# A change to a kernel

A Trainium2 kernel in raw Bass. Each change is traced through the code before it is run; then its result is given, and at the end why.

## The inputs

From the reference program:

~~~python
kernel_name = 'mk_xattn_ffn_d4_seqx_r8_e91ff7'
~~~

The reference program's inputs, by name, type and shape:

~~~text
x: float32 [128, 64, 128]
ctx_1024: float32 [128, 64, 128]
mask_Bx1xSxS2_if1: int32 [128, 1, 64, 64]
mask_Bx1x1xS2_bk0: bool [128, 1, 1, 64]
mask_Bx1xSxS2_ik1: int32 [128, 1, 64, 64]
mask_BxSxS2_ik1: int32 [128, 64, 64]
L0_xattn_W_q: float32 [128, 128]
L0_xattn_b_q: float32 [128]
L0_xattn_W_k: float32 [128, 128]
L0_xattn_b_k: float32 [128]
L0_xattn_W_v: float32 [128, 128]
L0_xattn_b_v: float32 [128]
L0_xattn_W_o: float32 [128, 128]
L0_xattn_b_o: float32 [128]
L0_ffn_gate_w: float32 [128, 8]
L0_ffn_gate_b: float32 [8]
L0_ffn_expert_w: float32 [8, 128, 128]
L0_ffn_expert_b: float32 [8, 128]
L1_xattn_Wq: float32 [128, 128]
L1_xattn_Wk: float32 [128, 128]
L1_xattn_Wv: float32 [128, 128]
L1_xattn_Wo: float32 [128, 128]
L1_xattn_rel_bias: float32 [16, 32]
L1_ffn_gate_w: float32 [2, 128]
L1_ffn_w1: float32 [2, 128, 512]
L1_ffn_b1: float32 [2, 512]
L1_ffn_w2: float32 [2, 512, 128]
L1_ffn_b2: float32 [2, 128]
L1_ffn_sw1: float32 [128, 512]
L1_ffn_sb1: float32 [512]
L1_ffn_sw2: float32 [512, 128]
L1_ffn_sb2: float32 [128]
L2_xattn_Wq: float32 [128, 128]
L2_xattn_bq: float32 [128]
L2_xattn_Wk: float32 [128, 128]
L2_xattn_bk: float32 [128]
L2_xattn_Wv: float32 [128, 128]
L2_xattn_bv: float32 [128]
L2_xattn_Wo: float32 [128, 128]
L2_xattn_bo: float32 [128]
L2_ffn_router_w: float32 [7, 128]
L2_ffn_routing_bias: float32 [7]
L2_ffn_sw1: float32 [352, 128]
L2_ffn_sw2: float32 [128, 352]
L2_ffn_sw3: float32 [352, 128]
L2_ffn_ew1: float32 [7, 352, 128]
L2_ffn_ew2: float32 [7, 128, 352]
L2_ffn_ew3: float32 [7, 352, 128]
L3_xattn_gamma: float32 [128]
L3_xattn_beta: float32 [128]
L3_ffn_Wq: float32 [4, 128, 128]
L3_ffn_bq: float32 [4, 128]
L3_ffn_Wk: float32 [4, 128, 128]
L3_ffn_bk: float32 [4, 128]
L3_ffn_Wv: float32 [4, 128, 128]
L3_ffn_bv: float32 [4, 128]
L3_ffn_Wg1: float32 [128, 128]
L3_ffn_bg1: float32 [128]
L3_ffn_Wg2: float32 [128, 4]
L3_ffn_bg2: float32 [4]
L3_ffn_Wo: float32 [128, 128]
L3_ffn_bo: float32 [128]
~~~

## The kernel

This version passes the check below. Parts that the changes do not touch are left out, as marked.

~~~python
from contextlib import ExitStack
import math
import numpy as np
import concourse.bass as bass
from concourse import mybir
ALU = mybir.AluOpType
ACT = mybir.ActivationFunctionType
AX = mybir.AxisListType
F32 = mybir.dt.float32
F32R = mybir.dt.float32r
BF16 = mybir.dt.bfloat16
I32 = mybir.dt.int32
U8 = mybir.dt.uint8
P = 128
S = 64
B2 = 2
H = 16
DH = P // H
RING = 4
EPS = 1e-5
MASKED = -(2.0 ** 100)
def wait(eng, sem, n, last=None):
    if isinstance(n, int):
        if last is not None:
            n = min(n, last)
        if n <= 0:
            return
    eng.wait_ge(sem, n)
# ... lines 29 to 51 left out
    c.sb = lambda name, shape, dt=F32: ctx.enter_context(nc.sbuf_tensor(name, shape, dt))
# ... lines 53 to 121 left out
def layernorm_scales(c, name, sems):
    with ExitStack() as ctx:
# ... lines 124 to 129 left out
        def _(dve):
# ... lines 131 to 134 left out
            dve.scalar_tensor_tensor(out=diff, in0=diff, scalar=P / 4.0, in1=diff,
                                     op0=ALU.mult, op1=ALU.mult).then_inc(step, 1)
# ... lines 137 to 139 left out
            dve.tensor_scalar(var, var, 1.0 / P, EPS, ALU.mult, ALU.add).then_inc(var_made, 1)
            dve.wait_ge(root_made, 1)
            dve.reciprocal(c.rstd[:, :], diff).then_inc(step, 1)
            dve.wait_ge(step, 6)
            dve.scalar_tensor_tensor(out=c.nmr[:, :], in0=mean, scalar=-0.5, in1=c.rstd[:, :],
                                     op0=ALU.mult, op1=ALU.mult).then_inc(step, 1)
# ... lines 146 to 150 left out
def attention(c, name, sems, w, linear=False, mask=None, key_mask=False, rel=None, scale=1.0,
              ctxT=None, q_bias=None, k_bias=None, v_bias_col=None, v_bias_row=None, out_bias=None,
# ... lines 153 to 156 left out
    masked = mask is not None
    with ExitStack() as ctx:
        sb = lambda n, shape, dt=F32: ctx.enter_context(nc.sbuf_tensor(f"{name}_{n}", shape, dt))
        pb = lambda n, shape: ctx.enter_context(nc.psum_tensor(f"{name}_{n}", shape, F32))
        sem = lambda n: sems(f"{name}_{n}")
        xhat = sb("xhat", [P, RING, NE, P])
        xT = sb("xT", [P, RING, NE, P])
        ctx_sb = None if moe else sb("ctxT", [P, RING, P])
        still = sb("still", [P, RING, P])
        flat = sb("flat", [P, RING, P])
        wide = sb("wide", [P, RING, B2, 4, S])
        Pr = sb("probs", [P, 2, H, S])
# ... lines 169 to 176 stand in the diff
            M_raw = sb("mask_raw", [P, RING, S], U8 if key_mask else I32)
            if linear:
                keep = sb("keep", [P, RING, S])
                fill = sb("fill", [P, RING, S])
# ... lines 181 to 187 stand in the diff
        psOY = pb("OY", [P, 512])
        ctx_loaded = [] if moe else [sem(f"ctx_loaded{r}") for r in range(RING)]
        mask_loaded = [sem(f"mask_loaded{r}") for r in range(RING)] if masked else []
        xn_made = sem("xn_made") if moe else None
        if linear:
            v_part, v_part_made = sb("v_part", [P, H, DH]), sem("v_part_made")
        xhat_made, xT_done, xT_kept = sem("xhat_made"), sem("xT_done"), sem("xT_kept")
        qk_done, qk_kept, v_done, v_kept = sem("qk_done"), sem("qk_kept"), sem("v_done"), sem("v_kept")
        wide_made, mask_made, s_rows, s_done = sem("wide_made"), sem("mask_made"), sem("s_rows"), sem("s_done")
        max_made, less_made, p_made = sem("max_made"), sem("less_made"), sem("p_made")
        pt0_done, pt1_done, pt0_kept, pt1_kept = sem("pt0_done"), sem("pt1_done"), sem("pt0_kept"), sem("pt1_kept")
        o_done, rden_made, on_made = sem("o_done"), sem("rden_made"), sem("on_made")
        oT_done, oT_kept, y_done = sem("oT_done"), sem("oT_kept"), sem("y_done")
        x_based, x_summed, stats_made, zeroed = sem("x_based"), sem("x_summed"), sem("stats_made"), sem("zeroed")
        def at(i, r, lag):
            u = i - lag
            if not isinstance(u, int) or 0 <= u < NT:
                yield u, (r - lag) % RING
# ... lines 206 to 209 left out
        def _(sp):
            def step(i, r):
                for u, s in at(i, r, 0):
                    if not moe:
                        wait(sp, v_done, u - 3)
                        sp.dma_start(ctx_sb[:, s, :], ctxT[:, bass.ds(u * P, P)]).then_inc(ctx_loaded[s], 16)
                    if masked:
                        wait(sp, mask_made, u - 3)
                        if key_mask:
                            for b in range(B2):
                                sp.dma_start(M_raw[S * b:S * b + S, s, :],
                                             mask[bass.ds(u * B2 + b, 1), :].broadcast_to([S, S])
                                             ).then_inc(mask_loaded[s], 16)
                        else:
                            sp.dma_start(M_raw[:, s, :], mask[bass.ds(u * P, P), :]).then_inc(mask_loaded[s], 16)
            if not moe or masked:
# ... lines 226 to 241 stand in the diff
                for u, s in at(i, r, 3):
                    wait(pool, qk_kept, u + 1)
                    wait(pool, s_done, u - 3)
                    pool.tensor_tensor(
                        wide[:, s],
                        flat[:, s, :].rearrange("p (b n) -> p b n", b=B2).unsqueeze(2).broadcast_to([P, B2, 4, S]),
                        c.head_of_row[:, :].unsqueeze(1).unsqueeze(3).broadcast_to([P, B2, 4, S]),
                        ALU.mult).then_inc(wide_made, 1)
            run_steps(pool, NT, DEPTH, RING, step)
        @block.tensor
        def _(pe):
            def step(i, r):
                for u, s in at(i, r, 4):
# ... lines 255 to 268 left out
                    for order, g in enumerate((0, 2, 1, 3)):
                        if order >= 2:
                            pe.wait_ge(s_rows, 2 * u + order - 1)
                        for b in range(B2):
                            mm = pe.matmul(psS[S * b:S * b + S, 256 * g:256 * g + 256],
                                           still[32 * g:32 * g + 32, s, S * b:S * b + S],
                                           wide[32 * g:32 * g + 32, s, b].rearrange("p j n -> p (j n)"),
                                           start=order < 2 and (linear or not masked), stop=True,
                                           skip_group_check=True)
                        if order < 2:
                            mm.then_inc(s_rows, 1)
                    mm.then_inc(s_done, 1)
# ... lines 281 to 287 stand in the diff
                                src = xT[:, s, e, :] if moe else ctx_sb[:, s, :]
                                mm = pe.matmul(o, src[:, b * S:b * S + S],
                                               w["v"][:, e, :].rearrange("k (g h d) -> k g h d", g=8, h=2)[:, :, h, :],
                                               start=b == 0 and e == 0, stop=e == NE - 1, skip_group_check=True)
                    mm.then_inc(v_done, 1)
                for u, s in at(i, r, 1):
                    wait(pe, xhat_made, u + 1)
                    wait(pe, xT_kept, u)
                    for e in range(NE):
                        mm = pe.transpose(psT[:, P * e:P * e + P], xhat[:, s, e, :], c.ident[:, :])
                    mm.then_inc(xT_done, 1)
                for u, s in at(i, r, 7):
# ... lines 300 to 306 stand in the diff
                        for gj in range(4 * half, 4 * half + 4):
                            mm = pe.transpose(psPT[:, P * gj:P * gj + P],
                                              Pr[:, s % 2, 2 * gj:2 * gj + 2, :].rearrange("p h k -> p (h k)"),
                                              c.ident[:, :])
                        mm.then_inc(done, 1)
                for u, s in at(i, r, 2):
                    wait(pe, xT_kept, u + 1)
                    wait(pe, qk_kept, u)
                    wait(pe, v_kept, u - 1)
                    if not moe:
                        wait(pe, ctx_loaded[s], turns(u, s, 16))
                    for o, key in ((0, "q"), (P, "k")):
                        for e in range(NE):
                            src = ctx_sb[:, s, :] if key == "k" and not moe else xT[:, s, e, :]
# ... lines 321 to 332 stand in the diff
                    wait(pe, pt1_kept, u + 1)
                    for b in range(B2):
                        for gj in range(8):
                            mm = pe.matmul(psO[S * b:S * b + S, 18 * gj:18 * gj + 18],
                                           PT[:, s % 2, gj, S * b:S * b + S],
                                           Vb[:, s, b, gj].rearrange("p h d -> p (h d)"),
                                           start=gj == 0, stop=True, skip_group_check=True)
                    mm.then_inc(o_done, 1)
            run_steps(pe, NT, DEPTH, RING, step)
        @block.scalar
        def _(act):
            act.wait_ge(zeroed, 3)
            def step(i, r):
# ... lines 346 to 352 stand in the diff
                    last.then_inc(v_kept, 1)
                for u, s in at(i, r, 1):
                    wait(act, xT_done, u + 1)
                    wait(act, v_done if moe else qk_done, u - 3)
                    act.activation(xT[:, s].rearrange("p e n -> p (e n)"), psT[:, 0:P * NE], ACT.Copy
                                   ).then_inc(xT_kept, 1)
                for u, s in at(i, r, 7):
                    wait(act, oT_done, u + 1)
                    wait(act, y_done, u - 3)
                    if moe:
                        for b in range(B2):
                            last = act.activation(oT[:, s, S * b:S * b + S], psOY[:, S * b:S * b + S], ACT.Identity,
                                                  bias=moe["v_bias"][:, bass.ds(B2 * u + b, 1)])
                        last.then_inc(oT_kept, 1)
                    elif v_bias_col is not None:
# ... lines 368 to 374 stand in the diff
                                   ).then_inc(pt0_kept, 1)
                for u, s in at(i, r, 2):
# ... lines 377 to 383 stand in the diff
                            act.activation(qd[:, s, cols], psQKV[:, cols], ACT.Identity, scale=scale,
                                           bias=moe["q_bias"][:, bass.ds(B2 * u + b, 1)])
                            last = act.activation(kd[:, s, cols], psQKV[:, P + S * b:P + S * b + S], ACT.Identity,
                                                  bias=moe["k_bias"][:, bass.ds(B2 * u + b, 1)])
                        last.then_inc(qk_kept, 1)
                    elif q_bias is not None:
                        act.activation(qd[:, s, :], psQKV[:, 0:P], ACT.Identity, scale=scale, bias=q_bias)
                        act.activation(kd[:, s, :], psQKV[:, P:2 * P], ACT.Identity, bias=k_bias).then_inc(qk_kept, 1)
                    else:
                        act.activation(qd[:, s, :], psQKV[:, 0:P], ACT.Copy)
                        act.activation(kd[:, s, :], psQKV[:, P:2 * P], ACT.Copy).then_inc(qk_kept, 1)
                if not linear:
                    for u, s in at(i, r, 4):
                        wait(act, less_made, u + 1)
                        wait(act, pt1_done, u - 1)
                        act.activation(Pr[:, s % 2].rearrange("p h n -> p (h n)"),
                                       less[:, s % 2].rearrange("p h n -> p (h n)"), ACT.Exp).then_inc(p_made, 1)
            run_steps(act, NT, DEPTH, RING, step)
        @block.vector
        def _(dve):
            def step(i, r):
                for u, s in at(i, r, 4):
                    wait(dve, s_done, u + 1)
                    S3 = psS[:, :].rearrange("p (h k) -> p h k", k=S)
                    if linear:
                        wait(dve, mask_made, u + 1)
                        wait(dve, p_made, u - 1)
                        dve.tensor_tensor(less[:, s % 2], S3, keep[:, s, :].unsqueeze(1).broadcast_to([P, H, S]),
                                          ALU.mult).then_inc(less_made, 1)
                    else:
                        dve.tensor_reduce(mx[:, s, :], S3, AX.X, ALU.max).then_inc(max_made, 1)
                        wait(dve, max_made, u + 1)
                        wait(dve, p_made, u - 1)
                        dve.tensor_tensor(less[:, s % 2], S3, mx[:, s, :].unsqueeze(2).broadcast_to([P, H, S]),
                                          ALU.subtract).then_inc(less_made, 1)
                for u, s in at(i, r, 0):
                    wait(dve, xT_done, u - 3)
                    if moe:
                        dve.tensor_scalar(moe["xn"][:, s, :], c.x[:, u, :], c.rstd[:, bass.ds(u, 1)],
                                          c.nmr[:, bass.ds(u, 1)], ALU.mult, ALU.add).then_inc(xn_made, 1)
                        wait(dve, xn_made, u + 1)
                        for e in range(NE):
                            last = dve.tensor_scalar(xhat[:, s, e, :], moe["xn"][:, s, :],
                                                     moe["w_tok"][:, u, e:e + 1], None, ALU.mult)
                        last.then_inc(xhat_made, 1)
                    else:
                        dve.tensor_scalar(xhat[:, s, 0, :], c.x[:, u, :], c.rstd[:, bass.ds(u, 1)],
                                          c.nmr[:, bass.ds(u, 1)], ALU.mult, ALU.add).then_inc(xhat_made, 1)
# ... lines 432 to 434 left out
                if masked:
                    for u, s in at(i, r, 2):
                        wait(dve, mask_loaded[s], turns(u, s, 32 if key_mask else 16))
                        if linear:
                            wait(dve, p_made, u - 3)
                            dve.tensor_scalar(keep[:, s], M_raw[:, s], 0.0, None, ALU.not_equal)
                            dve.tensor_scalar(fill[:, s], M_raw[:, s], 0.0, 1e-9, ALU.is_equal, ALU.mult
                                              ).then_inc(mask_made, 1)
                        else:
# ... lines 444 to 454 stand in the diff
                        wait(dve, x_based, u + 1)
# ... lines 456 to 480 stand in the diff
    nc = c.nc
    with ExitStack() as ctx:
        staged = [ctx.enter_context(nc.sbuf_tensor(f"{name}_staged{i}", shape, F32))
                  for i, (shape, _, _, _) in enumerate(parts)]
        load_weights(c, [(pick(t), src) for t, (_, loads, _, _) in zip(staged, parts) for pick, src in loads],
                     lambda n: sems(f"{name}_{n}"))
        block = ctx.enter_context(nc.Block())
        hi_made, lo_made = sems(name + "_hi"), sems(name + "_lo")
        @block.scalar
        def _(act):
            for t, (shape, _, hi, lo) in zip(staged, parts):
                act.activation(hi, t[tuple(slice(None) for _ in shape)], ACT.Copy).then_inc(hi_made, 1)
        @block.vector
        def _(dve):
            for i, (t, (shape, _, hi, lo)) in enumerate(zip(staged, parts)):
                dve.wait_ge(hi_made, i + 1)
                dve.tensor_tensor(lo, t[tuple(slice(None) for _ in shape)], hi, ALU.subtract).then_inc(lo_made, 1)
            dve.wait_ge(lo_made, len(parts))
# ... lines 499 to 504 left out
class Front:
    def __init__(self, c, name, ctx, sems):
        nc = c.nc
        self.c = c
        self.xhat = ctx.enter_context(nc.sbuf_tensor(name + "_xhat", [P, 2, GT, P], F32))
        self.xh = ctx.enter_context(nc.sbuf_tensor(name + "_xh", [P, 2, N4], F32R))
        self.xl = ctx.enter_context(nc.sbuf_tensor(name + "_xl", [P, 2, N4], F32R))
        self.psT = ctx.enter_context(nc.psum_tensor(name + "_psT", [P, N4], F32))
        self.xhat_made, self.xT_done = sems(name + "_xhat_made"), sems(name + "_xT_done")
        self.hi_made, self.lo_made = sems(name + "_xh_made"), sems(name + "_xl_made")
    def vector_norm(self, dve, u, s):
        wait(dve, self.xT_done, u - 1)
        for k in range(GT):
            t = u * GT + k
            last = dve.tensor_scalar(self.xhat[:, s, k, :], self.c.x[:, t, :], self.c.rstd[:, bass.ds(t, 1)],
                                     self.c.nmr[:, bass.ds(t, 1)], ALU.mult, ALU.add)
        last.then_inc(self.xhat_made, 1)
    def tensor_transpose(self, pe, u, s):
        wait(pe, self.xhat_made, u + 1)
        wait(pe, self.lo_made, u)
        for k in range(GT):
            last = pe.transpose(self.psT[:, P * k:P * k + P], self.xhat[:, s, k, :], self.c.ident[:, :])
        last.then_inc(self.xT_done, 1)
# ... lines 528 to 534 left out
    def at(i, r, lag):
        u = i - lag
        if not isinstance(u, int) or 0 <= u < NG:
            yield u, (r - lag) % 2
    return at
def gate_logits(c, name, sems, gate, bias, E):
    nc, NG = c.nc, c.NT // GT
    with ExitStack() as ctx:
        f = Front(c, name, ctx, sems)
        lT = ctx.enter_context(nc.sbuf_tensor(name + "_logitsT", [P, 2, N4], F32))
        psL = ctx.enter_context(nc.psum_tensor(name + "_psL", [P, N4], F32))
        psG = ctx.enter_context(nc.psum_tensor(name + "_psG", [P, N4], F32))
# ... lines 547 to 549 left out
        at = steps_of(NG)
# ... lines 551 to 603 left out
def soft_moe(c, name, sems, ew_hi, ew_lo, eb_blocks, E=8, THRESHOLD=0.1, HALF=4):
# ... lines 605 to 630 left out
    with ExitStack() as ctx:
        f = Front(c, name, ctx, sems)
        wq = ctx.enter_context(nc.sbuf_tensor(name + "_w4", [P, 2, GT * E], F32))
        wT = ctx.enter_context(nc.sbuf_tensor(name + "_w4T", [GT * E, 2, P], F32))
        psE = ctx.enter_context(nc.psum_tensor(name + "_psE", [P, 2, E * P], F32))
        psW = ctx.enter_context(nc.psum_tensor(name + "_psW", [P, N4], F32))
        psB = ctx.enter_context(nc.psum_tensor(name + "_psB", [P, N4], F32))
        wq_made, wT_done, wT_kept = sems(name + "_w4_made"), sems(name + "_w4T_done"), sems(name + "_w4T_kept")
        bias_done, bias_summed = sems(name + "_bias_done"), sems(name + "_bias_summed")
        parts = ctx.enter_context(nc.sbuf_tensor(name + "_parts", [P, 2, HALF, P], F32))
# ... lines 641 to 645 left out
        at = steps_of(NG)
# ... lines 647 to 680 left out
        def _(act):
            def step(i, r):
                for k in range(GT):
                    for u, s in at(i, r, 1):
# ... lines 685 to 687 left out
                        for j in range(HALF):
                            e = SUMS + j
                            last = act.activation(parts[:, k % 2, j, :], psE[:, k % 2, P * e:P * e + P], ACT.Copy,
                                                  scale=c.logits[:, t, e:e + 1])
# ... lines 692 to 753 left out
def routed_relu(c, name, sems, gd, w1, b1, w2, out_bias, HC=4):
    nc, NT, NG = c.nc, c.NT, c.NT // GT
    UNITS = 3 * HC
    with ExitStack() as ctx:
        f = Front(c, name, ctx, sems)
        sb = lambda n, shape, dt=F32: ctx.enter_context(nc.sbuf_tensor(f"{name}_{n}", shape, dt))
        pb = lambda n, shape: ctx.enter_context(nc.psum_tensor(f"{name}_{n}", shape, F32))
        sem = lambda n: sems(f"{name}_{n}")
        eh, el = sb("eh", [P, 2, 2, N4], F32R), sb("el", [P, 2, 2, N4], F32R)
# ... lines 763 to 765 left out
        psD, psH, psY, psO = pb("D", [P, N4]), pb("H", [P, 2, N4]), pb("Y", [P, 2, N4]), pb("O", [P, N4])
# ... lines 767 to 769 left out
        used, y_done, y_kept, o_done = sem("used"), sem("y_done"), sem("y_kept"), sem("o_done")
        based, summed, stats_made, split0 = sem("based"), sem("summed"), sem("stats"), sem("split0")
        block = ctx.enter_context(nc.Block())
        at = steps_of(NG)
# ... lines 774 to 781 left out
        def _(pe):
            def second(u, s, q):
# ... lines 784 to 786 left out
                mm = products(pe, psY[:, s, :], w2[0][:, q, :], w2[1][:, q, :], hh[:, q % 3, :], hl[:, q % 3, :],
                              first=q == 0, last=q == UNITS - 1)
                mm.then_inc(used, 1)
            def step(i, r):
                for q in range(UNITS):
# ... lines 792 to 801 stand in the diff
                            second(u, s, q - 3)
                    for u, s in at(i, r, 2):
                        if q < 3:
                            second(u, s, q + UNITS - 3)
                        if q == 4:
                            wait(pe, y_kept, u + 1)
                            wait(pe, summed, u * GT)
                            for k in range(GT):
                                mm = pe.transpose(psO[:, P * k:P * k + P], ysb[:, s, P * k:P * k + P],
                                                  c.ident[:, :])
                            mm.then_inc(o_done, 1)
# ... lines 813 to 819 stand in the diff
            run_steps(pe, NG, 2, 2, step)
        @block.scalar
        def _(act):
            def step(i, r):
                for q in range(UNITS):
                    for u, s in at(i, r, 1):
# ... lines 826 to 829 left out
                        act.activation(h[:, q % 3, :], psH[:, q % 2, :], ACT.Relu, bias=b1[:, q:q + 1]
                                       ).then_inc(h_kept, 1)
                    for u, s in at(i, r, 2):
                        if q == 2:
                            wait(act, used, u * UNITS + UNITS)
                            wait(act, o_done, u - 1)
                            act.activation(ysb[:, s, :], psY[:, s, :], ACT.Copy).then_inc(y_kept, 1)
# ... lines 837 to 854 left out
        def _(dve):
            def step(i, r):
                for q in range(UNITS):
# ... lines 858 to 866 left out
                    for u, s in at(i, r, 2):
# ... lines 868 to 871 left out
                        if q == 5:
                            wait(dve, based, u + 1)
                            wait(dve, o_done, u + 1)
                            for k in range(GT):
                                t = u * GT + k
                                dve.tensor_tensor(c.x[:, t, :], psO[:, P * k:P * k + P], c.x[:, t, :], ALU.add
# ... lines 878 to 883 left out
                    for u, s in at(i, r, 0):
                        if q == 3:
                            f.vector_norm(dve, u, s)
# ... lines 887 to 903 stand in the diff
            dve.wait_ge(stats_made, NT)
def route_tokens(c, name, sems, r, E):
    nc, NT = c.nc, c.NT
    NR = r.groups
    MOST = -(-NT * P // N4)
    with ExitStack() as ctx:
        sb = lambda n, shape, dt=F32: ctx.enter_context(nc.sbuf_tensor(f"{name}_{n}", shape, dt))
# ... lines 911 to 914 left out
        before, one = sb("before", [P, P], BF16), sb("one", [P, P], BF16)
# ... lines 916 to 926 left out
        hot_made, counted, normed, zeroed = sem("hot_made"), sem("counted"), sem("normed"), sem("zeroed")
# ... lines 928 to 946 left out
        def _(sp):
            sp.wait_ge(const, 1)
            for g in range(NR):
                sp.dma_start(r.sorted_x[g * N4:g * N4 + N4, :].rearrange("(t p) d -> p t d", p=P),
                             zero[:, :].rearrange("p (t d) -> p t d", d=P)).then_inc(zeroed, 16)
            sp.wait_ge(zeroed, 16 * NR)
        @block.scalar
        def _(act):
            act.wait_ge(clipped, 1)
            act.activation(L, L, ACT.Sigmoid).then_inc(sig, 1)
            with act.Fori(0, NT) as t:
                act.activation(r.xhat[:, t, :], c.x[:, t, :], ACT.Identity, bias=c.nmr[:, bass.ds(t, 1)],
                               scale=c.rstd[:, bass.ds(t, 1)]).then_inc(normed, 1)
# ... lines 960 to 1021 left out
        sb = lambda n, shape, dt=F32: ctx.enter_context(nc.sbuf_tensor(f"{name}_{n}", shape, dt))
        pb = lambda n, shape: ctx.enter_context(nc.psum_tensor(f"{name}_{n}", shape, F32))
# ... lines 1024 to 1028 left out
        psA, psG, psY, psO = pb("A", [P, 2, N4]), pb("G", [P, 2, N4]), pb("Y", [P, 2, N4]), pb("O", [P, N4])
        a_done, a_kept, h_made = sem("a_done"), sem("a_kept"), sem("h_made")
        hh_made, hl_made, used = sem("hh_made"), sem("hl_made"), sem("used")
        y_kept, o_done, o_kept = sem("y_kept"), sem("o_done"), sem("o_kept")
# ... lines 1033 to 1044 left out
        at = steps_of(NG)
# ... lines 1046 to 1254 left out
        bias = ctx.enter_context(nc.sbuf_tensor(name + "_bias", [P, H, S], F32))
# ... lines 1256 to 1296 left out
            kT, v = sb("ctxT", [P, RING, P]), sb("ctx", [P, RING, P])
# ... lines 1298 to 1306 left out
            zeroed, xhat_made, xT_done, xT_kept = sem("zeroed"), sem("xhat_made"), sem("xT_done"), sem("xT_kept")
            mb_made, s_done, scored, max_made = sem("mb_made"), sem("s_done"), sem("scored"), sem("max_made")
            p_made, pT_done, pT_kept, o_done = sem("p_made"), sem("pT_done"), sem("pT_kept"), sem("o_done")
            den_made, o_kept, stats_made = sem("den_made"), sem("o_kept"), sem("stats")
            block = ctx.enter_context(nc.Block())
            def at(i, r, lag):
                u = i - lag
                if not isinstance(u, int) or 0 <= u < NT:
                    yield u, (r - lag) % RING
# ... lines 1316 to 1442 left out
def mixture_gates(c, name, sems, wg1, bg1, wg2, bg2, bias_w, scratch, moe, scale, E=4, TOP_K=2):
    nc, NT = c.nc, c.NT
    NB = B2 * NT
    with ExitStack() as ctx:
        sb = lambda n, shape, dt=F32: ctx.enter_context(nc.sbuf_tensor(f"{name}_{n}", shape, dt))
        pb = lambda n, shape: ctx.enter_context(nc.psum_tensor(f"{name}_{n}", shape, F32))
# ... lines 1449 to 1562 left out
def program(nc, a, out, NT, stages):
    with ExitStack() as outer:
# ... lines 1565 to 1577 left out
        SC = DH ** -0.5
        def stage(name):
            ctx = ExitStack()
            parts = []
            def sb(n, shape, dt=F32):
                return ctx.enter_context(nc.sbuf_tensor(f"{name}_w_{n}", shape, dt))
# ... lines 1584 to 1613 left out
        if "L0f" in stages:
            free_semaphores()
            ctx, sb, take, parts = stage("L0f")
            with ctx:
# ... lines 1618 to 1620 left out
                eh, el = sb("ew_hi", [P, E * P], F32R), sb("ew_lo", [P, E * P], F32R)
# ... lines 1622 to 1640 left out
                soft_moe(c, "L0f", sems, eh, el, eb[:, :, :].rearrange("p t n -> p (t n)"))
        if "L1a" in stages:
            free_semaphores()
            ctx, sb, take, parts = stage("L1a")
            with ctx:
# ... lines 1646 to 1649 left out
                relative_bias(c, "L1a_rel", sems, a["L1_xattn_rel_bias"],
                              nc.dram_tensor("rel_scratch", [H, 2 * S], F32, kind="Internal").ap(), rel)
                layernorm_scales(c, "L1a", sems)
                attention(c, "L1a", sems, w, mask=a["mask1"], key_mask=True, rel=rel, ctxT=a["ctx_T"])
        if "L1f" in stages:
            free_semaphores()
            ctx, sb, take, parts = stage("L1f")
            with ctx:
                HID = a["L1_ffn_w1"].shape[2]
                HC = HID // P
                U = 3 * HC
                w1h, w1l = sb("w1_hi", [P, 3 * HID], F32R), sb("w1_lo", [P, 3 * HID], F32R)
                w2h, w2l = sb("w2_hi", [P, U, P], F32R), sb("w2_lo", [P, U, P], F32R)
# ... lines 1663 to 1669 stand in the diff
                g = take("gate", [P, 2], a["L1_ffn_gate_w"])
                load_weights(c, parts, lambda n: sems("L1f_" + n))
                with ExitStack() as pctx:
                    gd = pctx.enter_context(nc.sbuf_tensor("L1f_gd", [P, 1], F32))
# ... lines 1674 to 1676 left out
                    def _(dve):
                        run = chain(dve, done)
                        run(dve.tensor_tensor(ob[0][:, :], ob[0][:, :], ob[1][:, :], ALU.add))
                        run(dve.tensor_tensor(ob[0][:, :], ob[0][:, :], ob[2][:, :], ALU.add))
                        run(dve.tensor_tensor(gd[:, :], g[:, 1:2], g[:, 0:1], ALU.subtract))
                        run(dve.tensor_copy(gdh[:, :], gd[:, 0:1].broadcast_to([P, P])))
# ... lines 1683 to 1694 stand in the diff
                routed_relu(c, "L1f", sems, (gdh[:, :], gdl[:, :]), (w1h, w1l), b1, (w2h, w2l), ob[0][:, :], HC)
        if "L2a" in stages:
            free_semaphores()
            ctx, sb, take, parts = stage("L2a")
            with ctx:
                w = projections(take, "L2_xattn_W{}")
                bq, bk = (take(f"b{n}", [P, 1], column(a[f"L2_xattn_b{n}"])) for n in "qk")
                bv = take("bv", [P, P], everywhere(a["L2_xattn_bv"]))
                bo = take("bo", [P, P], everywhere(a["L2_xattn_bo"]))
                bqs = sb("bq_scaled", [P, 1])
# ... lines 1705 to 1711 stand in the diff
            ctx, sb, take, parts = stage("L2f")
            with ctx:
                E = a["L2_ffn_router_w"].shape[1]
                IP = a["L2_ffn_w"].shape[1] // 3
# ... lines 1716 to 1735 left out
        if "L3a" in stages:
            free_semaphores()
            ctx, sb, take, parts = stage("L3a")
            with ctx:
# ... lines 1740 to 1742 left out
                context_attention(c, "L3a", sems, a["ctx"], a["ctx_T"], a["mask3"], gamma[:, :], beta[:, :],
                                  P ** -0.5)
        if "L3f" in stages:
            free_semaphores()
            ctx, sb, take, parts = stage("L3f")
            with ctx:
# ... lines 1749 to 1763 left out
                mixture_gates(c, "L3f_gate", sems, wg1[:, :], bg1[:, :], wg2[:, :], bg2[0:B2 * NT, :], bias_w,
                              nc.dram_tensor("gate_scratch", [P, E], F32, kind="Internal").ap(), moe, SC)
                attention(c, "L3f", sems, w, moe=moe, scale=SC, out_bias=bo[:, :])
        store_x(c, out, sems)
def layout(inp):
    T = np.ascontiguousarray
    d = {}
    d["x"] = inp["x"].reshape(-1, P)
    d["ctx"] = inp["ctx_1024"].reshape(-1, P)
# ... lines 1773 to 1779 stand in the diff
            v = inp[n]
            if n.startswith(("L1_xattn_W", "L2_xattn_W")) or n in ("L2_ffn_router_w", "L1_ffn_gate_w"):
                v = T(v.T)
            if not n.startswith(("L2_ffn_ew", "L2_ffn_sw")):
                d[n] = v
    I = inp["L2_ffn_sw1"].shape[0]
    IC = -(-I // P)
    rows = []
    for w1, w3, w2 in [*zip(inp["L2_ffn_ew1"], inp["L2_ffn_ew3"], inp["L2_ffn_ew2"]),
                       (inp["L2_ffn_sw1"], inp["L2_ffn_sw3"], inp["L2_ffn_sw2"])]:
        up = [np.pad(w.T, ((0, 0), (0, IC * P - I))) for w in (w1, w3)]
# ... lines 1791 to 1806 left out
~~~

## The check

Each version is built for the chip and then run in the instruction-level simulator with its race detector on. The run must end, and the outputs must be finite and agree with the reference within bounds. A version can fail by a data race, a semaphore race, a deadlock, NaN or inf, wrong values, a read of memory that it has not written, or a refusal by the build. The simulator fills memory that was never written with NaN and refuses most reads of bytes that still belong to an earlier tile.

## Change 1, to the kernel above

~~~diff
--- before.py
+++ after.py
@@ -169,8 +169,11 @@
         On = sb("On", [P, RING, P])
         oT = sb("oT", [P, RING, P])
         less = sb("less_max", [P, 2, H, S])
-        PT = sb("probs_T", [P, 2, 8, P])
-        Vb = sb("Vblk", [P, RING, B2, 8, 2, DH + 1])
+        if linear:
+            Vn = sb("V", [P, RING, H, DH + 1])
+        else:
+            PT = sb("probs_T", [P, 2, 8, P])
+            Vb = sb("Vblk", [P, RING, B2, 8, 2, DH + 1])
         mx = sb("mx", [P, RING, H])
         rden = sb("rden", [P, RING, H])
         if masked:
@@ -181,7 +184,7 @@
             else:
                 Mb = sb("mask_bias", [P, RING, S], BF16)
         psS = pb("S", [P, 1024])
-        psPT = pb("PT", [P, 1024])
+        psPT = None if linear else pb("PT", [P, 1024])
         psT = pb("T", [P, 512])
         psQKV = pb("QKV", [P, 512])
         psO = pb("O", [P, 512])
@@ -226,16 +229,19 @@
                 run_steps(sp, NT, DEPTH, RING, step)
         @block.gpsimd
         def _(pool):
-            pool.memset(Vb[:, :, :, :, :, :], 0.0).then_inc(zeroed, 1)
-            pool.wait_ge(zeroed, 1)
-            pool.memset(Vb[0:S, :, :, :, 0, DH:DH + 1], 1.0).then_inc(zeroed, 1)
-            pool.memset(Vb[S:P, :, :, :, 1, DH:DH + 1], 1.0).then_inc(zeroed, 1)
+            if linear:
+                pool.memset(Vn[:, :, :, DH:DH + 1], 1.0).then_inc(zeroed, 3)
+            else:
+                pool.memset(Vb[:, :, :, :, :, :], 0.0).then_inc(zeroed, 1)
+                pool.wait_ge(zeroed, 1)
+                pool.memset(Vb[0:S, :, :, :, 0, DH:DH + 1], 1.0).then_inc(zeroed, 1)
+                pool.memset(Vb[S:P, :, :, :, 1, DH:DH + 1], 1.0).then_inc(zeroed, 1)
             pool.wait_ge(zeroed, 3)
             def step(i, r):
                 if linear:
                     for u, s in at(i, r, 4):
                         wait(pool, less_made, u + 1)
-                        wait(pool, pt1_done, u - 1)
+                        wait(pool, o_done, u - 1)
                         pool.tensor_tensor(Pr[:, s % 2], less[:, s % 2],
                                            fill[:, s, :].unsqueeze(1).broadcast_to([P, H, S]), ALU.add
                                            ).then_inc(p_made, 1)
@@ -281,7 +287,10 @@
                 for u, s in at(i, r, 4):
                     wait(pe, qk_kept, u + 2, NT)
                     wait(pe, v_kept, u)
-                    for b in range(B2):
+                    if linear:
+                        mm = pe.matmul(psQKV[:, 2 * P:3 * P], ctx_sb[:, s, :], w["v"][:, 0, :],
+                                       start=True, stop=True, skip_group_check=True)
+                    for b in range(0 if linear else B2):
                         for h in range(2):
                             o = psQKV[S * h:S * h + S, 256 + S * b:256 + S * b + S].rearrange("p (g d) -> p g d", d=DH)
                             for e in range(NE):
@@ -300,7 +309,7 @@
                     wait(pe, on_made, u + 1)
                     wait(pe, x_summed, u - 1)
                     pe.transpose(psOY[:, 0:P], On[:, s, :], c.ident[:, :]).then_inc(oT_done, 1)
-                for u, s in at(i, r, 5):
+                for u, s in at(i, r, 5) if not linear else ():
                     wait(pe, p_made, u + 1)
                     for half, (kept, done) in enumerate(((pt0_kept, pt0_done), (pt1_kept, pt1_done))):
                         wait(pe, kept, u)
@@ -321,12 +330,23 @@
                             mm = pe.matmul(psQKV[:, o:o + P], w[key][:, e, :], src,
                                            start=o == 0 and e == 0, stop=e == NE - 1, skip_group_check=True)
                     mm.then_inc(qk_done, 1)
+                for u, s in at(i, r, 5) if linear else ():
+                    wait(pe, on_made, u)
+                    wait(pe, v_kept, u + 1)
+                    wait(pe, p_made, u + 1)
                 for u, s in at(i, r, 8):
                     wait(pe, oT_kept, u + 2, NT)
                     wait(pe, x_summed, u)
                     pe.matmul(psOY[:, P:2 * P], oT[:, s, :], w["o"][:, :], start=True, stop=True
                               ).then_inc(y_done, 1)
-                for u, s in at(i, r, 6):
+                for u, s in at(i, r, 5) if linear else ():
+                    for h in range(H):
+                        for b in range(B2):
+                            rows = slice(S * b, S * b + S)
+                            mm = pe.matmul(psO[rows, (DH + 1) * h:(DH + 1) * (h + 1)], Pr[rows, s % 2, h, :],
+                                           Vn[rows, s, h, :], start=h == 0, stop=True, skip_group_check=True)
+                    mm.then_inc(o_done, 1)
+                for u, s in at(i, r, 6) if not linear else ():
                     wait(pe, on_made, u)
                     wait(pe, v_kept, u + 1)
                     wait(pe, pt0_kept, u + 1)
@@ -346,7 +366,10 @@
                 for u, s in at(i, r, 4):
                     wait(act, v_done, u + 1)
                     wait(act, o_done, u - 3)
-                    for h in range(2):
+                    if linear:
+                        last = act.activation(Vn[:, s, :, 0:DH],
+                                              psQKV[:, 2 * P:3 * P].rearrange("p (h d) -> p h d", d=DH), ACT.Copy)
+                    for h in range(0 if linear else 2):
                         last = act.activation(
                             Vb[S * h:S * h + S, s, :, :, h, 0:DH],
                             psQKV[S * h:S * h + S, 256:384].rearrange("p (b g d) -> p b g d", b=B2, g=8), ACT.Copy)
@@ -368,7 +391,7 @@
                         act.activation(oT[:, s, :], psOY[:, 0:P], ACT.Identity, bias=v_bias_col).then_inc(oT_kept, 1)
                     else:
                         act.activation(oT[:, s, :], psOY[:, 0:P], ACT.Copy).then_inc(oT_kept, 1)
-                for u, s in at(i, r, 5):
+                for u, s in at(i, r, 5) if not linear else ():
                     wait(act, pt0_done, u + 1)
                     wait(act, o_done, u - 1)
                     act.activation(PT[:, s % 2, 0:4, :].rearrange("p g n -> p (g n)"), psPT[:, 0:512], ACT.Copy
@@ -377,7 +400,7 @@
                     wait(act, qk_done, u + 1)
                     wait(act, s_done, u - 3)
                     wait(act, wide_made, u - 3)
-                    qd, kd = still, flat
+                    qd, kd = (flat, still) if linear else (still, flat)
                     if moe:
                         for b in range(B2):
                             cols = slice(S * b, S * b + S)
@@ -444,11 +467,33 @@
                             wait(dve, s_done, u - 3)
                             dve.tensor_scalar(Mb[:, s], M_raw[:, s], 0.0, MASKED, ALU.is_equal, ALU.mult
                                               ).then_inc(mask_made, 1)
-                for u, s in at(i, r, 5):
+                for u, s in at(i, r, 5) if not linear else ():
                     wait(dve, pt1_done, u + 1)
                     wait(dve, o_done, u - 1)
                     dve.tensor_copy(PT[:, s % 2, 4:8, :].rearrange("p g n -> p (g n)"), psPT[:, 512:1024]
                                     ).then_inc(pt1_kept, 1)
+                def normalised_output():
+                    for u, s in at(i, r, 6):
+                        wait(dve, o_done, u + 1)
+                        wait(dve, oT_done, u - 3)
+                        Ov = psO[:, 0:144].rearrange("p (h d) -> p h d", d=DH + 1)
+                        if linear:
+                            dve.tensor_copy(rden[:, s, :].unsqueeze(2), Ov[:, :, DH:DH + 1]).then_inc(rden_made, 1)
+                            wait(dve, rden_made, u + 1)
+                            dve.tensor_tensor(v_part[:, :, :], rden[:, s, :].unsqueeze(2).broadcast_to([P, H, DH]),
+                                              v_bias_row.rearrange("p (h d) -> p h d", d=DH), ALU.mult
+                                              ).then_inc(v_part_made, 1)
+                            wait(dve, v_part_made, u + 1)
+                            dve.tensor_tensor(On[:, s, :].rearrange("p (h d) -> p h d", d=DH), Ov[:, :, 0:DH],
+                                              v_part[:, :, :], ALU.add).then_inc(on_made, 1)
+                        else:
+                            dve.reciprocal(rden[:, s, :].unsqueeze(2), Ov[:, :, DH:DH + 1]).then_inc(rden_made, 1)
+                            wait(dve, rden_made, u + 1)
+                            dve.tensor_tensor(On[:, s, :].rearrange("p (h d) -> p h d", d=DH), Ov[:, :, 0:DH],
+                                              rden[:, s, :].unsqueeze(2).broadcast_to([P, H, DH]), ALU.mult
+                                              ).then_inc(on_made, 1)
+                if linear:
+                    normalised_output()
                 for u, s in at(i, r, 8):
                     wait(dve, y_done, u + 1)
                     if out_bias is not None:
@@ -456,25 +501,8 @@
                     dve.tensor_tensor(c.x[:, u, :], psOY[:, P:2 * P], c.x[:, u, :], ALU.add).then_inc(x_summed, 1)
                     wait(dve, x_summed, u + 1)
                     dve.bn_stats(c.stats[:, u, :], c.x[:, u, :]).then_inc(stats_made, 1)
-                for u, s in at(i, r, 6):
-                    wait(dve, o_done, u + 1)
-                    wait(dve, oT_done, u - 3)
-                    Ov = psO[:, 0:144].rearrange("p (h d) -> p h d", d=DH + 1)
-                    if linear:
-                        dve.tensor_copy(rden[:, s, :].unsqueeze(2), Ov[:, :, DH:DH + 1]).then_inc(rden_made, 1)
-                        wait(dve, rden_made, u + 1)
-                        dve.tensor_tensor(v_part[:, :, :], rden[:, s, :].unsqueeze(2).broadcast_to([P, H, DH]),
-                                          v_bias_row.rearrange("p (h d) -> p h d", d=DH), ALU.mult
-                                          ).then_inc(v_part_made, 1)
-                        wait(dve, v_part_made, u + 1)
-                        dve.tensor_tensor(On[:, s, :].rearrange("p (h d) -> p h d", d=DH), Ov[:, :, 0:DH],
-                                          v_part[:, :, :], ALU.add).then_inc(on_made, 1)
-                    else:
-                        dve.reciprocal(rden[:, s, :].unsqueeze(2), Ov[:, :, DH:DH + 1]).then_inc(rden_made, 1)
-                        wait(dve, rden_made, u + 1)
-                        dve.tensor_tensor(On[:, s, :].rearrange("p (h d) -> p h d", d=DH), Ov[:, :, 0:DH],
-                                          rden[:, s, :].unsqueeze(2).broadcast_to([P, H, DH]), ALU.mult
-                                          ).then_inc(on_made, 1)
+                if not linear:
+                    normalised_output()
             run_steps(dve, NT, DEPTH, RING, step)
             dve.wait_ge(stats_made, NT)
 def split_weights(c, name, parts, sems):
@@ -792,10 +820,12 @@
                     for u, s in at(i, r, 1):
                         n = u * UNITS + q
                         if q == 0:
+                            wait(pe, f.lo_made, u + 1)
+                        if q == HC:
                             wait(pe, split0, u + 1)
                         wait(pe, h_kept, n - 1)
-                        e = q // HC
-                        xh, xl = (f.xh[:, s, :], f.xl[:, s, :]) if e == 2 else (eh[:, s, e, :], el[:, s, e, :])
+                        e = q // HC - 1
+                        xh, xl = (f.xh[:, s, :], f.xl[:, s, :]) if e < 0 else (eh[:, s, e, :], el[:, s, e, :])
                         products(pe, psH[:, q % 2, :], w1[0][:, q * P:q * P + P], w1[1][:, q * P:q * P + P],
                                  xh, xl).then_inc(h_done, 1)
                         if q >= 3:
@@ -813,7 +843,7 @@
                     for u, s in at(i, r, 0):
                         if q == 5:
                             f.tensor_transpose(pe, u, s)
-                        if q == 7:
+                        if q == 8:
                             wait(pe, f.lo_made, u + 1)
                             wait(pe, masked, 2 * u)
                             products(pe, psD[:, :], gd[0], gd[1], f.xh[:, s, :], f.xl[:, s, :]).then_inc(d_done, 1)
@@ -887,17 +917,16 @@
                         if q == 6:
                             wait(dve, h_done, (u - 1) * UNITS)
                             f.vector_lo(dve, u, s)
-                        for at_q, dst, src in ((8, eh, f.xh), (9, el, f.xl)):
+                        for at_q, dst, src in ((9, eh, f.xh), (10, el, f.xl)):
                             if q == at_q:
                                 wait(dve, d_done, u + 1)
                                 wait(dve, f.lo_made, u + 1)
                                 dve.scalar_tensor_tensor(out=dst[:, s, 1, :], in0=psD[:, :], scalar=0.0,
                                                          in1=src[:, s, :], op0=ALU.is_gt, op1=ALU.mult
                                                          ).then_inc(masked, 1)
-                        if q == 10:
+                        if q == 11:
                             wait(dve, masked, 2 * u + 2)
                             dve.tensor_tensor(eh[:, s, 0, :], f.xh[:, s, :], eh[:, s, 1, :], ALU.subtract)
-                        if q == 11:
                             dve.tensor_tensor(el[:, s, 0, :], f.xl[:, s, :], el[:, s, 1, :], ALU.subtract
                                               ).then_inc(split0, 1)
             run_steps(dve, NG, 2, 2, step)
@@ -1663,7 +1692,7 @@
                 gdh, gdl = sb("gd_hi", [P, P], F32R), sb("gd_lo", [P, P], F32R)
                 b1 = sb("b1", [P, U])
                 for q in range(U):
-                    bias = a["L1_ffn_b1"][q // HC] if q < 2 * HC else a["L1_ffn_sb1"]
+                    bias = a["L1_ffn_b1"][q // HC - 1] if q >= HC else a["L1_ffn_sb1"]
                     parts.append((b1[:, q:q + 1], column(bias[q % HC * P:q % HC * P + P])))
                 ob = [take(f"ob{i}", [P, P], everywhere(v)) for i, v in
                       enumerate((a["L1_ffn_b2"][0], a["L1_ffn_b2"][1], a["L1_ffn_sb2"]))]
@@ -1683,12 +1712,12 @@
                         run(dve.tensor_tensor(gdl[:, :], gd[:, 0:1].broadcast_to([P, P]), gdh[:, :], ALU.subtract))
                 split_weights(c, "L1f_split", [
                     ([P, 3 * HID],
-                     [(lambda t, e=e: t[:, e * HID:e * HID + HID], a["L1_ffn_w1"][e]) for e in range(2)]
-                     + [(lambda t: t[:, 2 * HID:3 * HID], a["L1_ffn_sw1"])], w1h[:, :], w1l[:, :]),
+                     [(lambda t, e=e: t[:, (e + 1) * HID:(e + 2) * HID], a["L1_ffn_w1"][e]) for e in range(2)]
+                     + [(lambda t: t[:, 0:HID], a["L1_ffn_sw1"])], w1h[:, :], w1l[:, :]),
                     ([P, U, P],
-                     [(lambda t, e=e: t[:, e * HC:e * HC + HC, :], a["L1_ffn_w2"][e].rearrange("(c p) d -> p c d", p=P))
+                     [(lambda t, e=e: t[:, (e + 1) * HC:(e + 2) * HC, :], a["L1_ffn_w2"][e].rearrange("(c p) d -> p c d", p=P))
                       for e in range(2)]
-                     + [(lambda t: t[:, 2 * HC:U, :], a["L1_ffn_sw2"].rearrange("(c p) d -> p c d", p=P))],
+                     + [(lambda t: t[:, 0:HC, :], a["L1_ffn_sw2"].rearrange("(c p) d -> p c d", p=P))],
                      w2h[:, :, :], w2l[:, :, :]),
                 ], sems)
                 layernorm_scales(c, "L1f", sems)
@@ -1705,7 +1734,7 @@
                 load_weights(c, parts, lambda n: sems("L2a_" + n))
                 scaled("L2a", bqs[:, :], bq[:, :])
                 layernorm_scales(c, "L2a", sems)
-                attention(c, "L2a", sems, w, linear=True, mask=a["mask2"], scale=SC, ctxT=a["ctx_T"],
+                attention(c, "L2a", sems, w, linear=True, mask=a["mask2_T"], scale=SC, ctxT=a["ctx_T"],
                           q_bias=bqs[:, :], k_bias=bk[:, :], v_bias_row=bv[:, :], out_bias=bo[:, :])
         if "L2f" in stages:
             free_semaphores()
@@ -1773,7 +1802,7 @@
     d["ctx_T"] = T(d["ctx"].T)
     d["mask0"] = inp["mask_Bx1xSxS2_if1"].reshape(-1, S)
     d["mask1"] = inp["mask_Bx1x1xS2_bk0"].reshape(-1, S)
-    d["mask2"] = inp["mask_Bx1xSxS2_ik1"].reshape(-1, S)
+    d["mask2_T"] = T(inp["mask_Bx1xSxS2_ik1"].reshape(-1, S, S).transpose(0, 2, 1)).reshape(-1, S)
     d["mask3"] = inp["mask_BxSxS2_ik1"].reshape(-1, S)
     for n in inp:
         if n[0] == "L":
~~~

### Trace

1. Hunks in order.
 - Allocation: linear mode gets `Vn` [P,4,16,9] in place of `PT` and `Vb`; `psPT` becomes None.
 - Pool: one memset of `Vn`'s ninth column with `then_inc(zeroed, 3)`; the `Pr` guard moves from `pt1_done` to `o_done`.
 - PE: V as one 128x128 product into psQKV[256:384]; lag-5 transposes off; new lag-5 waits before lag 8; new lag-5 psO products after it; lag 6 off.
 - ACT: V copy into `Vn`; lag-5 copy off; `qd, kd` swapped.
 - DVE: lag-5 copy off; `normalised_output` runs before lag 8 in linear mode.
 - Routed FFN: shared expert first (e = q//HC - 1), `lo_made` at q 0, `split0` at q HC, psD product at q 8, masks at 9 and 10, both subtractions at 11; `b1`, w1 and w2 reordered.
 - L2a takes `mask2_T`; the layout builds it.

2. Names in linear mode. `Vb`, `PT` and `psPT` are read only in loops over `()`, in `range(0 if linear else 2)`, or in the Pool else branch. `last` and `mm` are set by the new lines. Space: `Vn` is 2304 bytes a partition; `PT` 8192 and `Vb` 4608 disappear.

3. Score orientation. The q result now goes to `flat`, k to `still`. `wide` is q masked by head. psS = still[32g.., k]^T x wide gives rows (b,k), columns (h,q), with 256g + 64j the head 4g+j. `keep` and `fill` must then be [k,q] per batch row. `reshape(-1,S,S).transpose(0,2,1)` reshaped to (-1,S) gives row 64b+k, column q. They agree. `flat` reuse waits on both `s_done, u-3` and `wide_made, u-3`, so the swapped readers are both covered.

4. V values. ctx_sb[feature, row]^T x w["v"][feature, 128] gives rows (b,k), columns (h d). The old rearrangement used head 2g+h, which is natural order. ACT copies to Vn[:, s, h, 0:8]; column 8 holds 1.0. The output for head h is Pr[k,q]^T x Vn[k,9] at psO columns 9h..9h+8, the layout of `Ov` with d=9. Rows are 64b+q. All 128 rows and 144 columns are written, so no stale psO word is read.

5. Do the has_written bits spoil psO? h=0 has start for b=0 (quadrants 0,1) and for b=1 (quadrants 2,3). The Trainium skill's PSUM page says the clear covers the bank and only the written quadrants, and that a later write overwrites where bits are clear. For h=1..15 the columns are disjoint, so they overwrite. For psQKV, V with start=True clears the q/k bits; their data was copied first through `qk_kept, u+2`. The next q product clears all again after `v_kept, u-1`, which at step i is i-3, tile i-4 copied. Closed.

6. Row tiles: b=0 reads rows 0-63, b=1 rows 64-127, both into psO's bank with nothing between. Is that a collision? The psS code separates g=0 and g=1 with `s_rows` because they share bank and quadrants. Here the outputs are in partitions 0-63 and 64-127. The Trainium skill's PSUM page reports the measured error for two row tiles in one bank x quadrant; it also quotes a vendor line about the whole bank. The quadrants differ, so the measured condition is not met, though some doubt remains. Within each quadrant, successive h use the same row tile.

7. `zeroed`: one Pool memset adds 3. ACT waits 3 before its steps and `v_kept` carries the order to PE. Only this increment feeds the semaphore. The Trainium skill gives 1 as the compute increment; whether a builder rejects 3 is not shown. The memset column and ACT's columns 0-7 are disjoint.

8. Ring reuse. `Vn` slot: ACT waits `o_done, u-3`, tile u-4 read. `Pr` slot s%2: Pool waits `o_done, u-1`, tile u-2 read. First trips: u=0 and u=1 wait for nothing; u=2 waits for 1. psO: PE waits `on_made, u`, tile u-1 read by DVE, including the earlier `rden` copy, waited by `rden_made`. DVE waits `o_done, u+1`.

9. Cycles, at step i. PE lag 5 (u=i-5) needs on_made i-5, from DVE step i lag 6, whose o_done i-5 came from PE step i-1. That DVE point comes after its lag 4, needing s_done i-3, which PE issued at the head of step i, and p_made i-5 from Pool step i-2. PE needs p_made i-4 from Pool step i-1, which needs o_done i-6 from PE step i-2. v_kept i-4 is ACT step i-1. DVE lag 8 now follows lag 6 and needs y_done i-7 from PE step i; PE reaches it without DVE's lag 8 of that step: lag 8 waits x_summed i-8, from DVE step i-1. ACT's lag 7 needs oT_done i-6, issued earlier on PE. The last trip (u=NT-1) has the same offsets; `oT_kept, u+2` is capped at NT. No cycle.

10. Removed waits. PE's lag 6 carried `pt0_kept`/`pt1_kept`, whose producers are gone; Pool's `pt1_done` wait is replaced. Nothing printed in linear mode still waits on a pt semaphore. Lines 255 to 268 are not printed, unaltered.

11. Routed FFN mapping. UNITS=12, HC=4. q 0..3: e=-1, `f.xh`, bias `sb1[q%4]`, w1 columns 0:HID from `sw1`, w2 chunks 0:HC from `sw2`. q 4..7: e=0, bias b1[0], w1 block 1. q 8..11: e=1, `eh[:, s, 1]`, block 2. All four arrays agree. psY still starts at q 0 and ends at 11.

12. FFN order. PE q 0 of tile u reads xh/xl after `lo_made, u+1`, DVE q 6 of the step before. q 4 reads eh[0] after `split0, u+1`, raised at q 11 by the el subtraction, last on in-order DVE after the eh one. That split is preceded by `masked, 2u+2`, so eh[1] and el[1] at q 8 are covered. Could eh be overwritten under a reader? DVE q 6 waits `h_done, (u-1)*UNITS`, so tile u-2 is finished before the writes at 9 to 11. psD: PE q 8 waits `masked, 2*u`; DVE q 9 waits `d_done, u+1`, issued by PE at q 8. PE at q 8 needs lo_made from DVE q 6, `masked` from the step before and unit work of earlier q; no cycle appears. Unit 5's split products precede DVE q 9.

13. Weighing. Values, reuse and waits close. The riskiest new access is the pair of row tiles writing psO, closed by outputs in `rows = slice(S * b, S * b + S)`, disjoint quadrants, and by `wait(pe, on_made, u)`. The increment of 3 is a smaller doubt. The forecast is that the version passes.

Verdict before the run: it passes the check (chance of passing: 87 in 100).

### Result

The version passed the check.

## Why change 1 passed

A near version deadlocked:

~~~text
DeadlockException: Deadlock detected!
simulate(): machine quiescent with 5 timeline(s) still parked — deadlock:
  Core 0: DVE waits for PE, PE waits for DVE.
  The program has branches, so an instruction said to be still to come may never run.
  Core 0: DVE is stuck at I-11650 (EventSemaphore, just before kernel.py:479): L2a_y_done (Sem138) is 0 and must be >= 1. PE I-10469 (Matmult, kernel.py:340) would add 1, but comes 2 instructions after I-10467, where PE is stuck; 15 more instructions would add to it.
[cut]
~~~

From that version to this one:

~~~diff
--- before.py
+++ after.py
@@ -473,4 +473,26 @@
                     dve.tensor_copy(PT[:, s % 2, 4:8, :].rearrange("p g n -> p (g n)"), psPT[:, 512:1024]
                                     ).then_inc(pt1_kept, 1)
+                def normalised_output():
+                    for u, s in at(i, r, 6):
+                        wait(dve, o_done, u + 1)
+                        wait(dve, oT_done, u - 3)
+                        Ov = psO[:, 0:144].rearrange("p (h d) -> p h d", d=DH + 1)
+                        if linear:
+                            dve.tensor_copy(rden[:, s, :].unsqueeze(2), Ov[:, :, DH:DH + 1]).then_inc(rden_made, 1)
+                            wait(dve, rden_made, u + 1)
+                            dve.tensor_tensor(v_part[:, :, :], rden[:, s, :].unsqueeze(2).broadcast_to([P, H, DH]),
+                                              v_bias_row.rearrange("p (h d) -> p h d", d=DH), ALU.mult
+                                              ).then_inc(v_part_made, 1)
+                            wait(dve, v_part_made, u + 1)
+                            dve.tensor_tensor(On[:, s, :].rearrange("p (h d) -> p h d", d=DH), Ov[:, :, 0:DH],
+                                              v_part[:, :, :], ALU.add).then_inc(on_made, 1)
+                        else:
+                            dve.reciprocal(rden[:, s, :].unsqueeze(2), Ov[:, :, DH:DH + 1]).then_inc(rden_made, 1)
+                            wait(dve, rden_made, u + 1)
+                            dve.tensor_tensor(On[:, s, :].rearrange("p (h d) -> p h d", d=DH), Ov[:, :, 0:DH],
+                                              rden[:, s, :].unsqueeze(2).broadcast_to([P, H, DH]), ALU.mult
+                                              ).then_inc(on_made, 1)
+                if linear:
+                    normalised_output()
                 for u, s in at(i, r, 8):
                     wait(dve, y_done, u + 1)
@@ -480,23 +502,6 @@
                     wait(dve, x_summed, u + 1)
                     dve.bn_stats(c.stats[:, u, :], c.x[:, u, :]).then_inc(stats_made, 1)
-                for u, s in at(i, r, 6):
-                    wait(dve, o_done, u + 1)
-                    wait(dve, oT_done, u - 3)
-                    Ov = psO[:, 0:144].rearrange("p (h d) -> p h d", d=DH + 1)
-                    if linear:
-                        dve.tensor_copy(rden[:, s, :].unsqueeze(2), Ov[:, :, DH:DH + 1]).then_inc(rden_made, 1)
-                        wait(dve, rden_made, u + 1)
-                        dve.tensor_tensor(v_part[:, :, :], rden[:, s, :].unsqueeze(2).broadcast_to([P, H, DH]),
-                                          v_bias_row.rearrange("p (h d) -> p h d", d=DH), ALU.mult
-                                          ).then_inc(v_part_made, 1)
-                        wait(dve, v_part_made, u + 1)
-                        dve.tensor_tensor(On[:, s, :].rearrange("p (h d) -> p h d", d=DH), Ov[:, :, 0:DH],
-                                          v_part[:, :, :], ALU.add).then_inc(on_made, 1)
-                    else:
-                        dve.reciprocal(rden[:, s, :].unsqueeze(2), Ov[:, :, DH:DH + 1]).then_inc(rden_made, 1)
-                        wait(dve, rden_made, u + 1)
-                        dve.tensor_tensor(On[:, s, :].rearrange("p (h d) -> p h d", d=DH), Ov[:, :, 0:DH],
-                                          rden[:, s, :].unsqueeze(2).broadcast_to([P, H, DH]), ALU.mult
-                                          ).then_inc(on_made, 1)
+                if not linear:
+                    normalised_output()
             run_steps(dve, NT, DEPTH, RING, step)
             dve.wait_ge(stats_made, NT)
~~~

The easiest place to break was the order of two blocks on the vector queue. In linear mode PE now runs `wait(pe, on_made, u)` for lag 5 before its lag-8 product, which raises `y_done`. At step 8 that is u=3, so PE needs `on_made` at 3: tile 2, which DVE normalises at lag 6 of the same step. DVE's lag 8 at step 8 is tile 0 and needs `y_done` at 1. The code therefore requires DVE to run lag 6 before lag 8. `if linear: normalised_output()` placed ahead of `for u, s in at(i, r, 8)` gives that order.

The near version kept lag 6 after lag 8. Its message matches: DVE is stuck with `L2a_y_done` at 0, needing 1. I-10469, which would add 1, lies 2 instructions after I-10467, where PE is parked. A count of 0 where 1 is needed means that this is tile 0. The message does not print PE's awaited semaphore, but it says that PE waits for DVE; by the code this is `on_made`, since DVE's unreached lag 6 of that step is the only missing producer among the lag-5 waits. The rule comes from the code: each queue runs in program order, and the increment that each side lacked lay behind the other side's wait. Non-linear mode has no lag-5 `on_made` wait on PE, so `if not linear: normalised_output()` can stay last.

The trace in hindsight. The forecast was right. Step 9 decided it: "DVE lag 8 now follows lag 6", with `on_made` i-5 coming from DVE step i and `y_done` i-7 from PE step i. Recounted at i=8 these are 3 and 1, matching the near message.

Step 13 ranks the psO row tiles as riskiest, but the near run shows that the queue order was the tighter point.

The pass settles step 7's doubt only for the build and simulator: the increment of 3 is accepted. Step 6's row-tile doubt is settled in the simulator only; on a chip it is not run. The skill's PSUM measurement concerns one bank and quadrant, while its quoted vendor line speaks of the whole bank. Step 10 leaves lines out of view and rests nothing on them.

To carry over. When a software-pipelined queue gains a wait ahead of an older block, find the step in which the other engine raises that semaphore, and check that this engine does not first wait for the block now queued behind the new wait.
